# A change to a kernel

A Trainium2 kernel in raw Bass for eight cores. Each change is traced through the code before it is run; then its result is given, and at the end why.

## The inputs

From the reference program:

~~~python
kernel_name = 'mk_sandwich_d1_jaxref_1024_da24b4'
~~~

The reference program's inputs, by name, type and shape, before any split over the cores:

~~~text
L0_attn_input_sequence: float32 [16, 4096, 1024]
L0_attn_steps_raw: float32 [256]
L0_attn_G_raw: float32 [256]
L0_attn_A_raw: float32 [256]
L0_attn_B_mat: float32 [256, 1024, 2]
L0_attn_C_mat: float32 [1024, 256, 2]
L0_attn_D_vec: float32 [1024]
L0_ffn_w1: float32 [4096, 1024]
L0_ffn_b1: float32 [4096]
L0_ffn_w2: float32 [1024, 4096]
L0_ffn_b2: float32 [1024]
~~~

## The kernel

This version passes the check below. Parts that the changes do not touch are left out, as marked.

~~~python
import numpy as np
from contextlib import ExitStack
import concourse.bass as bass
import concourse.mybir as mybir
from concourse.bass_utils import run_bass_kernel_spmd
F32 = mybir.dt.float32
BF16 = mybir.dt.bfloat16
FP8 = mybir.dt.float8e4
AF = mybir.ActivationFunctionType
ALU = mybir.AluOpType
H = 1024
P = 256
HF = 4096
# ... lines 14 to 19 stand in the diff
        self.n = 0
        self.at = {}
        self.final = False
    def did(self, *name):
        self.n += 1
        if name:
            self.at[name] = self.n
        return self.n
# ... lines 28 to 37 left out
def build_program(nc: bass.Bass, L=4096, SEQS=2):
    NCH = L // T
    NU = NCH * SEQS
# ... lines 41 to 48 left out
    d_b1 = nc.dram_tensor("b1", [HF], F32, kind="ExternalInput").ap()
# ... lines 50 to 53 left out
    s_w1 = nc.dram_tensor("scr_w1", [8, 128, 8 * 512], FP8, kind="Internal").ap()
    es = ExitStack()
    with es:
        def sb(name, shape, dt):
            return es.enter_context(nc.sbuf_tensor(name, shape, dt))
        cB = sb("cB", [128, 8 * 512], BF16)
        cC = sb("cC", [128, 4 * H], BF16)
        gab = sb("gab", [128, 4 * T], F32)
        gG = sb("gG", [128, 4 * T], F32)
        drep = sb("drep", [128, H], BF16)
        b2rep = sb("b2rep", [128, H], F32)
        a2rep = sb("a2rep", [128, H], F32)
        b1col = sb("b1col", [128, 32], F32)
        a1col = sb("a1col", [128, 32], F32)
# ... lines 68 to 71 left out
        w1r = [sb(f"w1r{r}", [128, 8 * 512], FP8) for r in range(3)]
        w2r = sb("w2r", [128, 32 * H], FP8)
        gel = sb("gel", [128, 32 * T], BF16)
        XS = sb("xs", [128, NSLOT * H], F32)
# ... lines 76 to 78 left out
        n1fm = sb("n1fm", [128, 8 * T], BF16)
        n2fm = sb("n2fm", [128, 8 * T], BF16)
        n2tm = [sb(f"n2tm{r}", [128, H], BF16) for r in range(2)]
        U = sb("u", [128, 4 * T], F32)
        ys = sb("ys", [128, 4 * T], BF16)
# ... lines 84 to 89 left out
        wst = [sb(f"wst{r}", [128, H], F32) for r in range(3)]
# ... lines 91 to 94 left out
        dlc = [sb(f"dlc{s}", [128, 4], F32) for s in range(SEQS)]
        dls = [sb(f"dls{s}", [128, 4], F32) for s in range(SEQS)]
        pce = sb("pce", [128, 4], F32)
        pse = sb("pse", [128, 4], F32)
        tt1 = sb("tt1", [128, 4], F32)
# ... lines 100 to 105 stand in the diff
        pt = [p.ap().bitcast(BF16) for p in ptf]
        def sem(name):
            return es.enter_context(nc.semaphore(name))
        pe_done = sem("pe_done")
        dve_done = sem("dve_done")
        act_done = sem("act_done")
# ... lines 112 to 119 stand in the diff
        d_st = [sem(f"d_st{r}") for r in range(NSLOT)]
        d_t1 = sem("d_t1")
        d_t3 = [sem(f"d_t3{r}") for r in range(2)]
        E_, V_, A_, G_ = Tally(), Tally(), Tally(), Tally()
        stageF = gel.ap().bitcast(F32)
        bcF = w2r.ap().bitcast(F32)
# ... lines 126 to 146 stand in the diff
        PV = {"steps_raw": 0, "G_raw": 2, "A_raw": 4}
        for k, nme in enumerate(("steps", "S", "r2", "r", "rinv", "alpha", "tau", "cth", "s2th",
# ... lines 149 to 152 left out
        def pvh(nme, h):
            return pv[:, PV[nme] + h:PV[nme] + h + 1]
        def sp_program(e):
            def load_xl(v, i):
                k = 4 * v + i
                if k >= 6:
                    e.wait_ge(act_done, A_["ap", 1, (k - 2) // 4, (k - 2) % 4])
                e.dma_start(out=xl[k % 2][:, :], in_=dram_tile(d_x, v, i)).then_inc(d_xl[k % 2], 16)
            def load_xs(v, m):
                k = 4 * v + m
# ... lines 163 to 169 stand in the diff
                e.wait_ge(dve_done, V_["out", u, m])
                e.dma_start(out=dram_tile(d_out, u, m), in_=slot(u, m)).then_inc(d_st[k], 16)
# ... lines 172 to 178 stand in the diff
                    e.wait_ge(act_done, A_["wabs", back])
                src = (d_w1[j * 128:(j + 1) * 128, :] if j < 32 else
                       d_w2[(j - 32) // 4 * 128:((j - 32) // 4 + 1) * 128, (j % 4) * 1024:(j % 4 + 1) * 1024])
# ... lines 182 to 200 stand in the diff
                e.wait_ge(act_done, A_["ap", 2, v, m])
                if m == 0:
                    e.wait_ge(pe_done, E_["f1", v - 1, 31])
                e.dma_start(out=n2fm.ap().rearrange("q (k j) -> q k j", k=8)[:, :, m * 128:(m + 1) * 128],
                            in_=n2tm[m % 2][:, :], transpose=True).then_inc(d_t3[m % 2], 16)
# ... lines 206 to 208 left out
            e.dma_start(out=pool[0][4:6, 0:128], in_=d_A.rearrange("(h p) -> h p", p=128)).then_inc(d_par, 16)
# ... lines 210 to 270 stand in the diff
                store(u - 1, 2)
# ... lines 272 to 310 left out
        def gp_program(e):
# ... lines 312 to 331 left out
            e.tensor_tensor(pva("rinv"), pva("r2"), mhalf[:, :], ALU.pow).then_inc(gp_done, 1)
            G_.did("rinv")
            for m in range(4):
# ... lines 335 to 367 stand in the diff
                ln(4, u - 1, 3)
# ... lines 369 to 389 left out
        def pe_program(e):
# ... lines 391 to 415 left out
            def pump(n):
                for j in range(wn[0], min(64, wn[0] + n)):
                    e.wait_ge(*staged(j))
                    s = stage(j)
                    for h in range(2):
                        four([s[:, (4 * h + k) * 128:(4 * h + k + 1) * 128] for k in range(4)], "w", j, h)
                wn[0] = min(64, wn[0] + n)
            def t1(v, i):
                e.wait_ge(act_done, A_["ap", 1, v, i])
                eight([n1tm[:, i * H + k * 128:i * H + (k + 1) * 128] for k in range(8)], "t1", v, i)
# ... lines 426 to 435 stand in the diff
                elif v == 1:
                    e.wait_ge(dve_done, V_["mix", 0, b + 2])
                elif v >= 2:
                    e.wait_ge(act_done, A_["gelu", v - 2, 30 + b])
                    if v == 2:
                        e.wait_ge(dve_done, V_["a2rep"])
                for k in range(8):
                    mm = e.matmul(bps(v, b), cB[:, k * 512 + b * 128:k * 512 + (b + 1) * 128],
                                  n1fm[:, k * T:(k + 1) * T], start=(k == 0), stop=(k == 7))
# ... lines 445 to 460 stand in the diff
                                      ys[:, kb * T + m * 128:kb * T + (m + 1) * 128],
                                      cC[:, kb * H + ng * 512:kb * H + (ng + 1) * 512],
                                      start=(kb == 0), stop=(kb == 3))
                mm.then_inc(pe_done, 1)
                E_.did("c", v, m)
            def ffn1(u, hb):
                g = 8 * u + hb // 4
                hbq = hb % 4
                if hbq == 0:
# ... lines 470 to 486 stand in the diff
                for k in range(8):
                    mm = e.matmul(pb[hb % 2][:, :], w[:, k * 512 + hbq * 128:k * 512 + (hbq + 1) * 128],
# ... lines 489 to 494 stand in the diff
                        e.wait_ge(act_done, A_["gelu", u, 29])
                    if m >= 2:
                        e.wait_ge(dve_done, V_["evA", u, m - 2])
                    elif u + 1 < NU:
                        e.wait_ge(dve_done, V_["mix", u + 1, 2 + m])
# ... lines 500 to 503 left out
                for ng in range(2):
                    mm = e.matmul(pcm[m % 2][:, ng * 512:(ng + 1) * 512],
# ... lines 506 to 518 left out
            for ng in range(2):
                mm = e.matmul(pcm[1][:, ng * 512:(ng + 1) * 512], ys[0:1, 1024:1152], ys[0:1, ng * 512:(ng + 1) * 512],
# ... lines 521 to 523 left out
            for ng in range(2):
                mm = e.matmul(pcm[0][:, ng * 512:(ng + 1) * 512], pool[0][0:1, 128:256],
                              XS[0:1, 6 * H + ng * 512:6 * H + (ng + 1) * 512], start=True, stop=True)
            mm.then_inc(pe_done, 1)
# ... lines 528 to 530 left out
            def b_turn(t_, pbk):
                e.wait_ge(act_done, A_["b16", pbk])
# ... lines 533 to 579 stand in the diff
                    if m == 0 and hb == 20:
                        e.wait_ge(dve_done, V_["dia"])
                        e.wait_ge(act_done, A_["gelu", 0, 31])
                        for ng in range(2):
                            mm = e.matmul(pb[ng][:, :], wst[1][:, 0:128], wst[0][:, ng * 512:(ng + 1) * 512],
                                          start=True, stop=True)
                        mm.then_inc(pe_done, 1)
# ... lines 587 to 606 left out
        def act_program(e):
            wn = [0]
            def pump(n):
                for j in range(wn[0], min(64, wn[0] + n)):
# ... lines 611 to 625 stand in the diff
                        e.activation(dst, ptf[BANK.get(("w", j, h), 0)][:, :].rearrange("q (k j) -> q k j", k=4), AF.Sign,
# ... lines 627 to 637 left out
            def t1_out(v, i):
                e.wait_ge(pe_done, E_["t1", v, i])
                e.copy(n1fm.ap().rearrange("q (k j) -> q k j", k=8)[:, :, i * 128:(i + 1) * 128],
                       pt[BANK.get(("t1", v, i), 0)].rearrange("q (k j) -> q k j", k=8)).then_inc(act_done, 1)
                A_.did("evac", "t1", v, i)
            def b_out(k):
                e.wait_ge(pe_done, E_["cB", k])
                e.copy(cB.ap().rearrange("q (k j) -> q k j", k=8)[:, :, k * 128:(k + 1) * 128],
                       pt[BANK.get(("cB", k), 0)].rearrange("q (k j) -> q k j", k=8)).then_inc(act_done, 1)
                A_.did("evac", "cB", k)
# ... lines 648 to 652 left out
            def b_scale(h):
                e.wait_ge(dve_done, V_["fscale"])
                e.wait_ge(d_BC[0], 32)
                e.activation(n2fm[:, h * 2048:(h + 1) * 2048], bcF[:, h * 2048:(h + 1) * 2048], AF.Identity,
                             scale=pvh("fscale", h)).then_inc(act_done, 1)
                A_.did("b16", h)
            def apply(L_, v, m, dst, src):
                k = 4 * (L_ - 1) + m
                e.wait_ge(gp_done, G_["ln", L_, v, m])
                e.activation(dst, src, AF.Identity, scale=rsn[:, 2 * k:2 * k + 1],
                             bias=rsn[:, 2 * k + 1:2 * k + 2]).then_inc(act_done, 1)
                A_.did("ap", L_, v, m)
            def n1(v, i):
                if v >= 1:
                    e.wait_ge(dve_done, V_["mix", v - 1, i])
                apply(1, v, i, n1tm[:, i * H:(i + 1) * H], slot(0, i) if v == 0 else xl[(4 * v + i) % 2][:, :])
            def n2(v, m):
# ... lines 670 to 673 left out
                elif m >= 2:
                    e.wait_ge(pe_done, E_["t3", 0, m - 2])
                elif v == 1:
                    e.wait_ge(pe_done, E_["t3", 0, m + 2])
                apply(2, v, m, n2tm[m % 2][:, :], slot(v, m))
            def mixed(v, m):
# ... lines 680 to 689 stand in the diff
            e.wait_ge(dve_done, V_["pv"])
            e.activation(pva("steps"), pva("steps_raw"), AF.Sigmoid).then_inc(act_done, 1)
            A_.did("sig")
            e.wait_ge(pe_done, E_["drep"])
            e.copy(drep[:, :], pcm[1][:, :]).then_inc(act_done, 1)
            A_.did("drep")
            e.wait_ge(dve_done, V_["tanhin"])
            e.activation(pva("alpha"), pva("tmpb"), AF.Tanh, scale=1.0 / 1.99).then_inc(act_done, 1)
            A_.did("tanh")
            e.wait_ge(pe_done, E_["b2rep"])
            e.copy(b2rep[:, :], pcm[0][:, :]).then_inc(act_done, 1)
# ... lines 701 to 746 stand in the diff
            if NU > 2:
                n1(2, 0)
# ... lines 749 to 797 left out
        def dve_program(e):
            sn = [0]
            M, A, S = ALU.mult, ALU.add, ALU.subtract
            def after(mark):
                e.wait_ge(dve_done, mark)
            def tt(out, in0, in1, op, *name):
                if V_.n:
                    e.wait_ge(dve_done, V_.n)
                e.tensor_tensor(out, in0, in1, op).then_inc(dve_done, 1)
                return V_.did(*name)
            def ts(out, in0, s1, s2, op0, op1, *name):
                if V_.n:
                    e.wait_ge(dve_done, V_.n)
                e.tensor_scalar(out, in0, s1, s2, op0, op1).then_inc(dve_done, 1)
                return V_.did(*name)
            def cp(out, in_, *name):
                if V_.n:
                    e.wait_ge(dve_done, V_.n)
                e.tensor_copy(out, in_).then_inc(dve_done, 1)
                return V_.did(*name)
# ... lines 818 to 832 left out
            def wabs(*js):
                for j in js:
                    e.wait_ge(pe_done, E_["w", j, 1])
                    e.tensor_reduce(a2acc[:, j - 32:j - 31], stage(j), mybir.AxisListType.X, A,
                                    apply_absolute_value=True).then_inc(dve_done, 1)
                    V_.did("wabs", j)
# ... lines 839 to 854 left out
            def stats1(v, i):
                k = 4 * v + i
                if v == 0:
                    e.wait_ge(d_xs[k], 16)
                    stats(1, v, i, slot(0, i))
                else:
                    e.wait_ge(d_xl[k % 2], 16 * (k // 2 - 1))
                    stats(1, v, i, xl[k % 2])
            def n2fm_in(v, m):
                evac(n2fm.ap().rearrange("q (k j) -> q k j", k=8)[:, :, m * 128:(m + 1) * 128], "t3", v, m)
            def dterm(v, i):
                if v == 0:
                    e.wait_ge(pe_done, E_["t1", 0, i])
                elif i == 0:
                    e.wait_ge(d_t1, 64 * v)
                e.tensor_tensor(n1tm[:, i * H:(i + 1) * H], drep[:, :], n1tm[:, i * H:(i + 1) * H], M).then_inc(dve_done, 1)
                V_.did("dt", v, i)
# ... lines 872 to 875 left out
            def umul(v, b):
                e.wait_ge(pe_done, E_["bu", v, b])
                if b >= 2 or v >= 1:
                    after(V_["ys", v if b >= 2 else v - 1, (b + 2) % 4])
                hp = b % 2
                e.tensor_tensor(u1(b), bps(v, b), gab[:, hp * T:(hp + 1) * T], M).then_inc(dve_done, 1)
# ... lines 882 to 887 stand in the diff
                e.tensor_tensor_scan(u1(b), u1(b), u1(b), dlc[s][:, b:b + 1], A, ALU.bypass).then_inc(dve_done, 1)
                V_.did("sc1", v, b)
                after(V_["u", v, b])
                e.tensor_tensor_scan(u2(b), u2(b), u2(b), dls[s][:, b:b + 1], A, ALU.bypass).then_inc(dve_done, 1)
                V_.did("sc2", v, b)
                after(V_["sc1", v, b])
                e.tensor_copy(pce[:, b:b + 1], u1(b)[:, T - 1:T]).then_inc(dve_done, 1)
# ... lines 895 to 908 left out
            def carry(v):
                s = v % SEQS
                tt(tt1[:, :], cAT[:, :], pce[:, :], M)
                tt(tt2[:, :], cST[:, :], pse[:, :], M)
                tt(tt3[:, :], cAT[:, :], pse[:, :], M)
                tt(tt4[:, :], cBT[:, :], pce[:, :], M)
                tt(dlc[s][:, :], tt1[:, :], tt2[:, :], A)
                tt(dls[s][:, :], tt3[:, :], tt4[:, :], S)
            def mix(v, m):
# ... lines 918 to 925 stand in the diff
                    after(V_["out", v - 2, 2 + m])
                elif v >= 1:
                    after(V_["x1", v - 1, (2, 1, 0, 3)[m]])
                e.tensor_tensor(q[:, :], pcm[m % 2][:, :], n1tm[:, m * H:(m + 1) * H], A).then_inc(dve_done, 1)
                after(V_.did("mix", v, m))
                stats(3, v, m, q)
            def x1(v, m):
                k = 4 * v + m
                e.wait_ge(d_xs[k % NSLOT], 16 * (k // NSLOT + 1))
                e.wait_ge(act_done, A_["ap", 3, v, m])
                e.tensor_tensor(slot(v, m), slot(v, m), pool[PIX[m]][:, :], A).then_inc(dve_done, 1)
                after(V_.did("x1", v, m))
                stats(2, v, m, slot(v, m))
# ... lines 939 to 998 left out
            mul("w2cr", "w2cr", "steps")
            mul("w2cr", "w2cr", "rinv")
# ... lines 1001 to 1008 stand in the diff
            big2 = pool[1].ap()
            ms(gab[:, 0:1], 1.0)
            ms(gab[:, T:T + 1], 1.0)
            ms(gab[:, 2 * T:2 * T + 1], 0.0)
            ms(gab[:, 3 * T:3 * T + 1], 0.0)
# ... lines 1014 to 1021 stand in the diff
                t1v = big[:, 0:4 * n].rearrange("q (k h t) -> q k h t", k=2, h=2)
                t2v = big2[:, 0:4 * n].rearrange("q (k h t) -> q k h t", k=2, h=2)
                e.wait_ge(dve_done, V_.n)
                e.tensor_tensor(tt1[:, 0:2], g4[:, 1, :, w_ - 1], pva("ns2"), M).then_inc(dve_done, 1)
# ... lines 1026 to 1029 left out
                e.tensor_tensor(t2v[:, 1, :, :], g4[:, 0, :, 1:1 + n], bw.to_broadcast([128, 2, n]), M).then_inc(dve_done, 1)
                V_.did()
                after(b0)
                e.tensor_tensor(t2v[:, 0, :, :], g4[:, 1, :, 1:1 + n],
                                tt1[:, 0:2].unsqueeze(2).to_broadcast([128, 2, n]), M).then_inc(dve_done, 1)
                V_.did()
# ... lines 1036 to 1054 stand in the diff
            tt(cAT[:, 0:2], tt1[:, 0:2], tt2[:, 0:2], S)
            tt(tt1[:, 0:2], bt, a1, M)
            tt(tt2[:, 0:2], at, b1, M)
            tt(cBT[:, 0:2], tt1[:, 0:2], tt2[:, 0:2], A)
            cp(cAT[:, 2:4], cAT[:, 0:2])
# ... lines 1060 to 1143 stand in the diff
            tt(a2v[:, :, 0], a2v[:, :, 0], a2v[:, :, 1], A)
            ts(a2col[:, :], a2v[:, :, 0], 1.0 / HF, None, M, ALU.bypass)
# ... lines 1146 to 1275 left out
~~~

## The check

Each version is built for the chip and then run in the instruction-level simulator with its race detector on. The run must end, and the outputs must be finite and agree with the reference within bounds. A version can fail by a data race, a semaphore race, a deadlock, NaN or inf, wrong values, a read of memory that it has not written, or a refusal by the build. The simulator fills memory that was never written with NaN and refuses most reads of bytes that still belong to an earlier tile.

## Change 1, to the kernel above

~~~diff
--- before.py
+++ after.py
@@ -14,6 +14,7 @@
 T = 512
 EPS = 1e-5
 NSLOT = 7
+HT = 256
 SCRATCH = 1024
 class Tally:
     def __init__(self):
@@ -100,6 +101,7 @@
         tt2 = sb("tt2", [128, 4], F32)
         tt3 = sb("tt3", [128, 4], F32)
         tt4 = sb("tt4", [128, 4], F32)
+        one = [sb(f"one{k}", [128, 2], F32) for k in range(3)]
         pb = [es.enter_context(nc.psum_tensor(f"pb{r}", [128, 512], F32)) for r in range(2)]
         pcm = [es.enter_context(nc.psum_tensor(f"pc{r}", [128, 1024], F32)) for r in range(2)]
         ptf = [es.enter_context(nc.psum_tensor(f"pt{r}", [128, 512], F32)) for r in range(2)]
@@ -112,8 +114,8 @@
         gp_done = sem("gp_done")
         d_par = sem("d_par")
         d_BC = [sem("d_B"), sem("d_C")]
-        d_wst = [sem(f"d_wst{r}") for r in range(12)]
-        d_w1w = [sem(f"d_w1w{r}") for r in range(3)]
+        d_wst = [sem(f"d_wst{r}") for r in range(20)]
+        d_w1w = [sem(f"d_w1w{r}") for r in range(8)]
         d_w1s = [sem(f"d_w1r{r}") for r in range(3)]
         d_xl = [sem(f"d_xl{r}") for r in range(2)]
         d_xs = [sem(f"d_xs{r}") for r in range(NSLOT)]
@@ -126,21 +128,29 @@
         slots8 = XS.ap().bitcast(FP8)
         BANK = {}
         def stage(j):
+            if j < 16:
+                return stageF[:, (j % 8) * H:(j % 8 + 1) * H]
             if j < 32:
-                return stageF[:, (j % 8) * H:(j % 8 + 1) * H]
-            return wst[j % 4][:, :] if j % 4 < 3 else pool[2][:, :]
+                return bcF[:, (j % 8) * H:(j % 8 + 1) * H]
+            return wst[j % 4][:, :] if j % 4 < 3 else XS[:, 6 * H:7 * H]
         def staged(j):
-            return (d_wst[j % 8], 16 * (j // 8 + 1)) if j < 32 else (d_wst[8 + j % 4], 16 * ((j - 32) // 4 + 1))
+            if j < 32:
+                return d_wst[j // 16 * 8 + j % 8], 16 * (j // 8 % 2 + 1)
+            return d_wst[16 + j % 4], 16 * ((j - 32) // 4 + 1)
         def turned(p):
-            return slots8[:, (4 + p % 3) * 4 * H:(5 + p % 3) * 4 * H]
+            return w1r[p - 3].ap() if 3 <= p < 6 else slots8[:, (4 + p % 3) * 4 * H:(5 + p % 3) * 4 * H]
         def by_dve(j):
-            return j >= 32 and j % 2 == 0
+            return j >= 40 and j % 2 == 0
         def slot(u, m):
             k = (4 * u + m) % NSLOT
             return XS[:, k * H:(k + 1) * H]
         def dram_tile(d, u, m):
             c, s = u // SEQS, u % SEQS
             return d[s, c * T + m * 128:c * T + (m + 1) * 128, :]
+        def bhalf(b):
+            return pcm[b // 2][:, (b % 2) * 512:(b % 2) * 512 + HT]
+        def fhalf(hb):
+            return pb[hb % 2][:, 0:HT]
         def bps(v, b):
             return pcm[b % 2][:, 0:512] if v == 1 else pb[b % 2][:, :]
         PIX = (0, 1, 0, 2)
@@ -163,7 +173,12 @@
                 if k >= NSLOT:
                     e.wait_ge(d_st[k % NSLOT], 16 * (k // NSLOT))
                 elif k >= 4:
-                    e.wait_ge(d_w1w[k - 4], 16 * len(range(k - 4, 8, 3)))
+                    e.wait_ge(pe_done, E_["f1a", 31])
+                    e.wait_ge(d_w1w[k - 4], 16)
+                    if k < 6:
+                        e.wait_ge(d_w1w[k + 2], 16)
+                    else:
+                        e.wait_ge(act_done, A_["wabs", 63])
                 e.dma_start(out=slot(v, m), in_=dram_tile(d_x, v, m)).then_inc(d_xs[k % NSLOT], 16)
             def store(u, m):
                 k = (4 * u + m) % NSLOT
@@ -172,7 +187,12 @@
             def load_w(j):
                 back = j - 8 if j < 32 else j - 4
                 if j == 35:
-                    e.wait_ge(dve_done, V_["x1", 0, 3])
+                    e.wait_ge(pe_done, E_["f1a", 11])
+                    e.wait_ge(d_w1w[2], 16)
+                elif 16 <= j < 20:
+                    e.wait_ge(act_done, A_["b16", 1])
+                elif 20 <= j < 24:
+                    e.wait_ge(pe_done, E_["cC", 3, 1])
                 elif j >= 36 and by_dve(back):
                     e.wait_ge(dve_done, V_["wabs", back])
                 elif 8 <= j < 32 or j >= 36:
@@ -182,19 +202,22 @@
                 e.dma_start(out=stage(j), in_=src).then_inc(staged(j)[0], 16)
             def keep_w1(p):
                 e.wait_ge(act_done, A_["wsgn", 4 * p + 3, 1])
-                e.dma_start(out=s_w1[p, :, :], in_=turned(p)).then_inc(d_w1w[p % 3], 16)
+                e.dma_start(out=s_w1[p, :, :], in_=turned(p)).then_inc(d_w1w[p], 16)
             def load_w1(n):
                 if n >= 8 * NU:
                     return
                 if n >= 3:
                     e.wait_ge(pe_done, E_["f1", (n - 3) // 8, ((n - 3) % 8) * 4 + 3])
+                if n < 3:
+                    e.wait_ge(pe_done, E_["f1a", 4 * n + 15])
+                    e.wait_ge(d_w1w[n + 3], 16)
                 if n < 8:
-                    e.wait_ge(d_w1w[n % 3], 16 * (n // 3 + 1))
+                    e.wait_ge(d_w1w[n], 16)
                 e.dma_start(out=w1r[n % 3][:, :], in_=s_w1[n % 8, :, :]).then_inc(d_w1s[n % 3], 16)
             def turn1(w, i):
                 e.wait_ge(act_done, A_["ap", 1, w, i])
                 if i == 0:
-                    e.wait_ge(pe_done, E_["bu", w - 1, 3])
+                    e.wait_ge(pe_done, E_["bu", w - 1, 3] if w >= 2 else E_["bu", 0, 1, 3])
                 e.dma_start(out=n1fm.ap().rearrange("q (k j) -> q k j", k=8)[:, :, i * 128:(i + 1) * 128],
                             in_=n1tm[:, i * H:(i + 1) * H], transpose=True).then_inc(d_t1, 16)
             def turn3(v, m):
@@ -210,61 +233,69 @@
             e.dma_start(out=pool[0][32:64, 0:128], in_=d_b1.rearrange("(a p) -> a p", p=128)).then_inc(d_par, 16)
             e.dma_start(out=pool[2][0:1, :], in_=d_D[None, :]).then_inc(d_par, 16)
             e.dma_start(out=XS[0:1, 6 * H:7 * H], in_=d_b2[None, :]).then_inc(d_par, 16)
-            for m in range(4):
-                load_xs(0, m)
+            load_xs(0, 0)
+            load_xs(0, 1)
+            load_w(0)
+            load_w(1)
             for h in range(2):
                 e.dma_start(out=bcF[:, h * 2048:(h + 1) * 2048],
                             in_=d_B[h * 128:(h + 1) * 128, :, :].rearrange("p h t -> p (h t)")).then_inc(d_BC[0], 16)
-            for j in range(8):
+            for j in range(2, 6):
                 load_w(j)
             e.dma_start(out=bcF[:, 4096:8192].rearrange("p (db qt) -> p db qt", db=8),
                         in_=d_C.rearrange("(db p) q t -> p db (q t)", p=128)).then_inc(d_BC[1], 16)
+            load_w(6)
+            load_w(7)
+            load_xs(0, 2)
+            load_xs(0, 3)
             for j in range(8, 32):
                 load_w(j)
                 if j % 4 == 3 and j >= 11:
                     keep_w1((j - 11) // 4)
-                if j >= 27 and j < 30:
-                    load_w1(j - 27)
-            if NU > 1:
-                load_xl(1, 0)
-                load_xl(1, 1)
-            for j in range(32, 64):
-                if j == 35:
-                    keep_w1(6)
+                if j in (20, 21):
+                    load_xl(1, j - 20)
+            load_w(32)
+            load_w(33)
+            load_w(34)
+            keep_w1(6)
+            load_w(35)
+            load_w1(0)
+            keep_w1(7)
+            load_w(36)
+            load_w1(1)
+            load_w(37)
+            load_w1(2)
+            load_w(38)
+            load_w(39)
+            turn1(1, 0)
+            turn1(1, 1)
+            load_xl(1, 2)
+            load_xl(1, 3)
+            load_xs(1, 0)
+            load_xs(1, 1)
+            for j in range(40, 64):
                 load_w(j)
-                if j == 35:
-                    keep_w1(7)
-                if j in (36, 39, 44, 49, 54, 59):
-                    load_w1((36, 39, 44, 49, 54, 59).index(j) + 3)
-                if j == 38 and NU > 1:
-                    load_xl(1, 2)
-                if j == 39 and NU > 1:
-                    load_xl(1, 3)
-                if j in (40, 41, 45, 46) and NU > 1:
-                    turn1(1, (40, 41, 45, 46).index(j))
-                if j in (45, 46, 47) and NU > 1:
-                    load_xs(1, j - 45)
-            for n in (9, 10):
+                if j in (43, 46, 49, 52, 55):
+                    load_w1((43, 46, 49, 52, 55).index(j) + 3)
+                if j in (44, 45):
+                    turn1(1, j - 42)
+            for n in range(8, 11):
                 load_w1(n)
-            if NU > 2:
-                load_xl(2, 0)
-                load_xl(2, 1)
-                load_xl(2, 2)
-                load_xl(2, 3)
-                turn1(2, 0)
-                turn1(2, 1)
-            if NU > 1:
-                turn3(1, 0)
-                turn3(1, 1)
-            if NU > 2:
-                turn1(2, 2)
-                turn1(2, 3)
-            if NU > 1:
-                turn3(1, 2)
+            load_xs(1, 2)
+            load_xl(2, 0)
+            load_xl(2, 1)
+            load_xl(2, 2)
+            load_xl(2, 3)
+            turn1(2, 0)
+            turn1(2, 1)
+            turn3(1, 0)
+            turn3(1, 1)
+            turn1(2, 2)
+            turn1(2, 3)
+            turn3(1, 2)
             store(0, 0)
-            if NU > 1:
-                load_xs(1, 3)
-                turn3(1, 3)
+            load_xs(1, 3)
+            turn3(1, 3)
             store(0, 1)
             for u in range(1, NU):
                 v, w = u + 1, u + 2
@@ -335,33 +366,30 @@
                 ln(1, 0, m)
             ln(3, 0, 0)
             ln(3, 0, 1)
+            ln(2, 0, 0)
+            ln(2, 0, 1)
+            ln(1, 1, 0)
+            ln(1, 1, 1)
             ln(3, 0, 2)
-            ln(2, 0, 0)
             ln(3, 0, 3)
-            ln(2, 0, 1)
             ln(2, 0, 2)
             ln(2, 0, 3)
-            if NU > 1:
-                for i in range(4):
-                    ln(1, 1, i)
-                ln(3, 1, 0)
-                ln(3, 1, 1)
-                ln(2, 1, 0)
-                ln(3, 1, 2)
-                ln(3, 1, 3)
-            if NU > 2:
-                ln(1, 2, 0)
-                ln(1, 2, 1)
-            if NU > 1:
-                ln(2, 1, 1)
-                ln(2, 1, 2)
+            ln(1, 1, 2)
+            ln(1, 1, 3)
+            ln(3, 1, 0)
+            ln(3, 1, 1)
+            ln(2, 1, 0)
+            ln(3, 1, 2)
+            ln(3, 1, 3)
+            ln(1, 2, 0)
+            ln(1, 2, 1)
+            ln(2, 1, 1)
+            ln(2, 1, 2)
             ln(4, 0, 0)
-            if NU > 2:
-                ln(1, 2, 2)
-                ln(1, 2, 3)
+            ln(1, 2, 2)
+            ln(1, 2, 3)
             ln(4, 0, 1)
-            if NU > 1:
-                ln(2, 1, 3)
+            ln(2, 1, 3)
             ln(4, 0, 2)
             for u in range(1, NU):
                 v, w = u + 1, u + 2
@@ -426,10 +454,21 @@
             def t3(v, m):
                 e.wait_ge(act_done, A_["ap", 2, v, m])
                 eight([n2tm[m % 2][:, k * 128:(k + 1) * 128] for k in range(8)], "t3", v, m)
+            def b_half(h, b):
+                if b == 0:
+                    e.wait_ge(act_done, A_["evac", "t1", 0, 2 * h + 1])
+                    e.wait_ge(act_done, A_["evac", "cB", 3])
+                if h == 1 and b % 2 == 0:
+                    e.wait_ge(dve_done, V_["mix", 0, b // 2])
+                elif b == 0:
+                    e.wait_ge(act_done, A_["b2rep"])
+                for k in range(8):
+                    mm = e.matmul(bhalf(b), cB[:, k * 512 + b * 128:k * 512 + (b + 1) * 128],
+                                  n1fm[:, k * T + h * HT:k * T + (h + 1) * HT], start=(k == 0), stop=(k == 7))
+                mm.then_inc(pe_done, 1)
+                E_.did("bu", 0, h, b)
             def b_group(v, b):
-                if b == 0 and v == 0:
-                    e.wait_ge(act_done, A_["evac", "t1", 0, 3])
-                elif b == 0:
+                if b == 0:
                     e.wait_ge(d_t1, 64 * v)
                 if b >= 2:
                     e.wait_ge(dve_done, V_["u", v, b - 2])
@@ -445,16 +484,16 @@
                 mm.then_inc(pe_done, 1)
                 E_.did("bu", v, b)
             def c_tile(v, m):
-                if m == 0:
+                if v == 0:
+                    e.wait_ge(dve_done, V_["ysh", m // 2, 3])
+                elif m == 0:
                     e.wait_ge(dve_done, V_["ys", v, 3])
-                if m >= 2:
+                if v >= 1 and m >= 2:
                     e.wait_ge(dve_done, V_["mix", v, m - 2])
                 elif v >= 2:
                     e.wait_ge(dve_done, V_["evA", v - 2, 2 + m])
                 elif v == 1:
                     e.wait_ge(dve_done, V_["u", 1, 2 + m])
-                else:
-                    e.wait_ge(act_done, A_["b2rep"])
                 for kb in range(4):
                     for ng in range(2):
                         mm = e.matmul(pcm[m % 2][:, ng * 512:(ng + 1) * 512],
@@ -470,17 +509,11 @@
                     e.wait_ge(d_w1s[g % 3], 16 * (g // 3 + 1))
                 if hb >= 2:
                     e.wait_ge(act_done, A_["gelu", u, hb - 2])
-                elif u == 0:
-                    e.wait_ge(dve_done, V_["u", 0, 2 + hb])
                 elif u + 1 < NU:
                     e.wait_ge(dve_done, V_["u", u + 1, 2 + hb])
-                elif u >= 2:
+                else:
                     e.wait_ge(act_done, A_["gelu", u - 1, 30 + hb])
-                else:
-                    e.wait_ge(dve_done, V_["a2rep"])
-                if hb == 0 and u == 0:
-                    e.wait_ge(dve_done, V_["evac", "t3", 0, 3])
-                elif hb == 0:
+                if hb == 0:
                     e.wait_ge(d_t3[0], 32 * u)
                     e.wait_ge(d_t3[1], 32 * u)
                 w = w1r[g % 3]
@@ -489,6 +522,35 @@
                                   n2fm[:, k * T:(k + 1) * T], start=(k == 0), stop=(k == 7))
                 mm.then_inc(pe_done, 1)
                 E_.did("f1", u, hb)
+            def ffn1a(hb):
+                p, hbq = hb // 4, hb % 4
+                e.wait_ge(act_done, A_["wsgn", hb, 1])
+                if hb >= 2:
+                    e.wait_ge(act_done, A_["gelua", hb - 2])
+                if hb == 0:
+                    e.wait_ge(dve_done, V_["evac", "t3", 0, 1])
+                w = turned(p)
+                for k in range(8):
+                    mm = e.matmul(fhalf(hb), w[:, k * 512 + hbq * 128:k * 512 + (hbq + 1) * 128],
+                                  n2fm[:, k * T:k * T + HT], start=(k == 0), stop=(k == 7))
+                mm.then_inc(pe_done, 1)
+                E_.did("f1a", hb)
+            def ffn1b(hb):
+                g, hbq = hb // 4, hb % 4
+                if hbq == 0:
+                    e.wait_ge(d_w1s[g % 3], 16 * (g // 3 + 1))
+                if hb >= 2:
+                    e.wait_ge(act_done, A_["gelu", 0, hb - 2])
+                else:
+                    e.wait_ge(act_done, A_["gelua", 30 + hb])
+                if hb == 0:
+                    e.wait_ge(dve_done, V_["evac", "t3", 0, 3])
+                w = w1r[g % 3]
+                for k in range(8):
+                    mm = e.matmul(fhalf(hb), w[:, k * 512 + hbq * 128:k * 512 + (hbq + 1) * 128],
+                                  n2fm[:, k * T + HT:(k + 1) * T], start=(k == 0), stop=(k == 7))
+                mm.then_inc(pe_done, 1)
+                E_.did("f1", 0, hb)
             def ffn2(u, m, hb):
                 if hb == 0:
                     if m == 0:
@@ -533,47 +595,44 @@
                 eight([bview[:, pbk, hb * 128:(hb + 1) * 128, t_] for hb in range(8)], "cB", t_ * 2 + pbk)
             t1(0, 0)
             t1(0, 1)
-            b_turn(0, 0)
-            b_turn(0, 1)
-            t1(0, 2)
-            t1(0, 3)
-            b_turn(1, 0)
-            b_turn(1, 1)
-            for b in range(2):
-                b_group(0, b)
-            pump(8)
+            pump(2)
+            for k in range(4):
+                b_turn(k // 2, k % 2)
+            for b in range(4):
+                b_half(0, b)
+            pump(4)
             e.wait_ge(d_BC[1], 16)
             for kphi in range(4):
                 for h in range(2):
                     four([cview[:, 4 * h + db, (kphi % 2) * 128:(kphi % 2 + 1) * 128, kphi // 2] for db in range(4)],
                          "cC", kphi, h)
-            pump(2)
-            b_group(0, 2)
-            pump(2)
-            b_group(0, 3)
-            pump(8)
+            pump(6)
             c_tile(0, 0)
             c_tile(0, 1)
-            pump(1)
-            c_tile(0, 2)
-            pump(1)
-            c_tile(0, 3)
             pump(2)
             t3(0, 0)
-            pump(3)
             t3(0, 1)
-            pump(3)
+            pump(2)
+            t1(0, 2)
+            t1(0, 3)
+            for hb in range(32):
+                ffn1a(hb)
+                if hb < 16 or hb % 2 == 0:
+                    pump(1)
+                if hb in (17, 18, 19, 20):
+                    b_half(1, hb - 17)
+                if hb in (29, 31):
+                    c_tile(0, 2 + (29, 31).index(hb))
             t3(0, 2)
-            pump(2)
             t3(0, 3)
             for hb in range(32):
-                ffn1(0, hb)
-                pump(1)
-                if NU > 1:
-                    if hb in (15, 16, 18, 20):
-                        b_group(1, (15, 16, 18, 20).index(hb))
-                    if hb in (27, 28, 30, 31):
-                        c_tile(1, (27, 28, 30, 31).index(hb))
+                ffn1b(hb)
+                if hb % 4 != 3:
+                    pump(1)
+                if hb in (8, 9, 11, 13):
+                    b_group(1, (8, 9, 11, 13).index(hb))
+                if hb in (27, 28, 30, 31):
+                    c_tile(1, (27, 28, 30, 31).index(hb))
             for m in range(4):
                 for hb in range(32):
                     ffn2(0, m, hb)
@@ -611,15 +670,16 @@
                     for h in range(2):
                         if j < 32:
                             p, hbq = j // 4, j % 4
-                            if hbq == 0 and p >= 3 and h == 0:
-                                e.wait_ge(d_w1w[p % 3], 16 * (p // 3))
+                            if hbq == 0 and p >= 6 and h == 0:
+                                e.wait_ge(pe_done, E_["f1a", 4 * p - 21])
+                                e.wait_ge(d_w1w[p - 6], 16)
                             elif j < 12 and hbq == 0 and h == 0:
                                 e.wait_ge(pe_done, E_["b2rep"])
                             dst = turned(p).rearrange("q (k j) -> q k j", k=8)[:, 4 * h:4 * h + 4, hbq * 128:(hbq + 1) * 128]
                         else:
                             db, q = (j - 32) // 4, j % 4
                             if j == 32 and h == 0:
-                                e.wait_ge(pe_done, E_["cC", 3, 1])
+                                e.wait_ge(act_done, A_["wabs", 31])
                             dst = w2r.ap().rearrange("q (b d) -> q b d", b=32)[:, q * 8 + 4 * h:q * 8 + 4 * h + 4,
                                                                              db * 128:(db + 1) * 128]
                         e.wait_ge(pe_done, E_["w", j, h])
@@ -680,10 +740,20 @@
                 apply(3, v, m, pool[PIX[m]][:, :], pool[PIX[m]][:, :])
             def last(u, m):
                 apply(4, u, m, pool[m % 2][:, :], pool[m % 2][:, :])
+            def gelu_half(h, hb):
+                if h == 0:
+                    e.wait_ge(pe_done, E_["f1a", hb])
+                    e.wait_ge(act_done, A_["wabs", max(15, hb)])
+                else:
+                    e.wait_ge(pe_done, E_["f1", 0, hb])
+                e.activation(gel[:, hb * T + h * HT:hb * T + (h + 1) * HT], fhalf(hb), AF.Gelu, bias=b1col[:, hb:hb + 1],
+                             scale=a1col[:, hb:hb + 1]).then_inc(act_done, 1)
+                if h == 0:
+                    A_.did("gelua", hb)
+                else:
+                    A_.did("gelu", 0, hb)
             def gelu(u, hb):
                 e.wait_ge(pe_done, E_["f1", u, hb])
-                if u == 0:
-                    e.wait_ge(act_done, A_["wabs", 24 + hb // 4])
                 e.activation(gel[:, hb * T:(hb + 1) * T], pb[hb % 2][:, :], AF.Gelu, bias=b1col[:, hb:hb + 1],
                              scale=a1col[:, hb:hb + 1]).then_inc(act_done, 1)
                 A_.did("gelu", u, hb)
@@ -701,46 +771,51 @@
             A_.did("b2rep")
             n1(0, 0)
             n1(0, 1)
-            b_scale(0)
             t1_out(0, 0)
             t1_out(0, 1)
+            pump(2)
+            b_scale(0)
             b_scale(1)
-            n1(0, 2)
-            n1(0, 3)
-            b_out(0)
-            b_out(1)
-            t1_out(0, 2)
-            t1_out(0, 3)
-            b_out(2)
-            b_out(3)
-            pump(8)
+            for k in range(4):
+                b_out(k)
+            pump(4)
             for k in range(4):
                 for h in range(2):
                     c_out(k, h)
-            pump(12)
+            pump(6)
             mixed(0, 0)
             pump(1)
             mixed(0, 1)
-            pump(3)
+            pump(1)
+            n2(0, 0)
+            n2(0, 1)
+            pump(2)
+            n1(0, 2)
+            n1(0, 3)
+            t1_out(0, 2)
+            t1_out(0, 3)
+            for hb in range(32):
+                if hb < 16:
+                    pump(1)
+                gelu_half(0, hb)
+                if hb >= 16 and hb % 2 == 0:
+                    pump(1)
+                if hb in (13, 14):
+                    n1(1, hb - 13)
             mixed(0, 2)
-            n2(0, 0)
             mixed(0, 3)
-            n2(0, 1)
-            pump(3)
             n2(0, 2)
-            pump(3)
             n2(0, 3)
-            pump(2)
             for hb in range(32):
-                gelu(0, hb)
-                pump(1)
-                if NU > 1:
-                    if hb in (5, 6, 10, 11):
-                        n1(1, (5, 6, 10, 11).index(hb))
-                    if hb == 29:
-                        mixed(1, 0)
-                    if hb == 31:
-                        mixed(1, 1)
+                gelu_half(1, hb)
+                if hb % 4 != 3:
+                    pump(1)
+                if hb in (1, 2):
+                    n1(1, 1 + hb)
+                if hb == 29:
+                    mixed(1, 0)
+                if hb == 31:
+                    mixed(1, 1)
             if NU > 1:
                 mixed(1, 2)
                 mixed(1, 3)
@@ -882,6 +957,37 @@
                 V_.did("u1", v, b)
                 e.tensor_tensor(u2(b), bps(v, b), gab[:, (2 + hp) * T:(3 + hp) * T], M).then_inc(dve_done, 1)
                 V_.did("u", v, b)
+            def umul_half(h, b):
+                e.wait_ge(pe_done, E_["bu", 0, h, b])
+                if h == 1:
+                    after(V_["ysh", 0, b])
+                hp = b % 2
+                for k in range(2):
+                    e.tensor_tensor(uh(k, b), bhalf(b), gab[:, (2 * k + hp) * T + h * HT:(2 * k + hp) * T + (h + 1) * HT],
+                                    M).then_inc(dve_done, 1)
+                    V_.did("uh", h, b)
+            def uh(k, b):
+                return U[:, (4 * k + b) * HT:(4 * k + b + 1) * HT]
+            def tail_half(h, b):
+                hp = b % 2
+                after(V_["uh", h, b])
+                for k, (d0, pe_) in enumerate(((dlc[0], pce), (dls[0], pse))):
+                    e.tensor_tensor_scan(uh(k, b), uh(k, b), uh(k, b), (pe_ if h else d0)[:, b:b + 1], A,
+                                         ALU.bypass).then_inc(dve_done, 1)
+                    V_.did("sch", k)
+                for k, pe_ in enumerate((pce, pse)):
+                    after(V_["sch", k])
+                    e.tensor_copy(pe_[:, b:b + 1], uh(k, b)[:, HT - 1:HT]).then_inc(dve_done, 1)
+                    V_.did("peh", k)
+                for k in range(2):
+                    after(V_["peh", k])
+                    e.tensor_tensor(uh(k, b), uh(k, b), gG[:, (2 * k + hp) * T + h * HT:(2 * k + hp) * T + (h + 1) * HT],
+                                    M).then_inc(dve_done, 1)
+                    V_.did()
+                after(V_.n)
+                e.tensor_tensor(ys[:, b * T + h * HT:b * T + (h + 1) * HT], uh(0, b), uh(1, b), A).then_inc(dve_done, 1)
+                V_.did("ysh", h, b)
+                V_.at["ys", 0, b] = V_.n
             def tail(v, b):
                 s, hp = v % SEQS, b % 2
                 after(V_["u1", v, b])
@@ -918,8 +1024,6 @@
                 q = pool[PIX[m]]
                 e.wait_ge(pe_done, E_["c", v, m])
                 after(V_["dt", v, m])
-                if v == 1 and m == 3:
-                    e.wait_ge(act_done, A_["wabs", 63])
                 if m == 2:
                     after(V_["x1", v, 0])
                 elif v >= 2 and m < 2:
@@ -1001,8 +1105,6 @@
             mul("ss2", "steps", "s2th")
             ts(pva("ns2"), pva("s2th"), -1.0, None, M, ALU.bypass)
             mul("rc", "rinv", "cth")
-            stats1(0, 2)
-            stats1(0, 3)
             g4 = gab.ap().rearrange("q (k h t) -> q k h t", k=2, h=2)
             e.wait_ge(pe_done, E_["b2rep"])
             big = pool[0].ap()
@@ -1014,8 +1116,7 @@
             tt(g4[:, 0, :, 1], pva("rc"), pva("rc"), ALU.max)
             cp(g4[:, 1, :, 1], pva("rinv"))
             after(V_.n)
-            w_ = 2
-            while w_ < T:
+            def extend(w_):
                 n = min(w_ - 1, T - w_)
                 cw = g4[:, 0, :, w_ - 1:w_]
                 bw = g4[:, 1, :, w_ - 1:w_]
@@ -1036,19 +1137,61 @@
                 after(V_.n)
                 e.tensor_tensor(g4[:, :, :, w_:w_ + n], t1v, t2v, A).then_inc(dve_done, 1)
                 V_.did()
-                w_ = w_ + n
+                return w_ + n
+            tab = gG.ap().rearrange("q (k h t) -> q k h t", k=2, h=2)
             scw = pool[2].ap()
-            for h in range(2):
-                rb = pvh("r", h).to_broadcast([128, T])
-                e.tensor_tensor_scan(scw[:, h * T:(h + 1) * T], rb, rb, pvh("rinv", h), M, ALU.bypass).then_inc(dve_done, 1)
-                V_.did()
-            tab = U.ap().rearrange("q (k h t) -> q k h t", k=2, h=2)
-            for k in range(2):
-                tt(tab[:, k, :, :], g4[:, k, :, :], scw.rearrange("q (h t) -> q h t", h=2), M)
-            for k in range(2):
-                tt(tab[:, k, :, :], tab[:, k, :, :], scw.rearrange("q (h t) -> q h t", h=2), M)
+            scv = scw[:, 0:2 * HT].rearrange("q (h t) -> q h t", h=2)
+            def powers(z):
+                after(V_.n)
+                for h in range(2):
+                    rb = pvh("r", h).to_broadcast([128, HT])
+                    e.tensor_tensor_scan(scw[:, h * HT:(h + 1) * HT], rb, rb, one[2][:, h:h + 1] if z else pvh("rinv", h),
+                                         M, ALU.bypass).then_inc(dve_done, 1)
+                    V_.did()
+                cp(one[2][:, :], scv[:, :, HT - 1])
+                for k in range(2):
+                    tt(tab[:, k, :, z * HT:(z + 1) * HT], g4[:, k, :, z * HT:(z + 1) * HT], scv, M)
+                for k in range(2):
+                    tt(tab[:, k, :, z * HT:(z + 1) * HT], tab[:, k, :, z * HT:(z + 1) * HT], scv, M)
+            def weigh(z):
+                for h in range(2):
+                    Ah = gG[:, h * T + z * HT:h * T + (z + 1) * HT]
+                    Bh = gG[:, (2 + h) * T + z * HT:(2 + h) * T + (z + 1) * HT]
+                    ts(big[:, 0:HT], Ah, pvh("steps", h), None, M, ALU.bypass)
+                    ts(big2[:, 0:HT], Ah, pvh("w2cr", h), None, M, ALU.bypass)
+                    after(V_.n)
+                    e.scalar_tensor_tensor(Ah, Bh, pvh("w2cr", h), big[:, 0:HT], M, A).then_inc(dve_done, 1)
+                    V_.did()
+                    after(V_.n)
+                    e.scalar_tensor_tensor(Bh, Bh, pvh("ss2", h), big2[:, 0:HT], M, S).then_inc(dve_done, 1)
+                    V_.did()
+            w_ = 2
+            while w_ <= HT:
+                w_ = extend(w_)
+            powers(0)
+            cp(one[0][:, :], tab[:, 0, :, 1])
+            cp(one[1][:, :], tab[:, 1, :, 1])
+            weigh(0)
+            e.wait_ge(act_done, A_["drep"])
+            dterm(0, 0)
+            dterm(0, 1)
+            after(V_.n)
+            for b in range(4):
+                umul_half(0, b)
+            for b in range(4):
+                tail_half(0, b)
+            stats1(0, 2)
+            stats1(0, 3)
+            mix(0, 0)
+            mix(0, 1)
+            x1(0, 0)
+            x1(0, 1)
+            extend(w_)
+            n2fm_in(0, 0)
+            n2fm_in(0, 1)
+            powers(1)
             at, bt = tab[:, 0, :, T - 1], tab[:, 1, :, T - 1]
-            a1, b1 = tab[:, 0, :, 1], tab[:, 1, :, 1]
+            a1, b1 = one[0][:, :], one[1][:, :]
             tt(tt1[:, 0:2], at, a1, M)
             tt(tt2[:, 0:2], bt, b1, M)
             tt(tt2[:, 0:2], tt2[:, 0:2], pva("s2th"), M)
@@ -1060,84 +1203,48 @@
             cp(cBT[:, 2:4], cBT[:, 0:2])
             tt(cST[:, 0:2], cBT[:, 0:2], pva("s2th"), M)
             cp(cST[:, 2:4], cST[:, 0:2])
-            for h in range(2):
-                Ah, Bh = tab[:, 0, h, :], tab[:, 1, h, :]
-                G1h, G2h = gG[:, h * T:(h + 1) * T], gG[:, (2 + h) * T:(3 + h) * T]
-                ts(big[:, 0:T], Ah, pvh("steps", h), None, M, ALU.bypass)
-                after(V_.n)
-                e.scalar_tensor_tensor(G1h, Bh, pvh("w2cr", h), big[:, 0:T], M, A).then_inc(dve_done, 1)
-                V_.did()
-                ts(big2[:, 0:T], Ah, pvh("w2cr", h), None, M, ALU.bypass)
-                after(V_.n)
-                e.scalar_tensor_tensor(G2h, Bh, pvh("ss2", h), big2[:, 0:T], M, S).then_inc(dve_done, 1)
-                V_.did()
-            e.wait_ge(act_done, A_["drep"])
-            for i in range(4):
-                dterm(0, i)
+            weigh(1)
+            dterm(0, 2)
+            dterm(0, 3)
             after(V_.n)
-            umul(0, 0)
-            umul(0, 1)
-            tail(0, 0)
-            umul(0, 2)
-            tail(0, 1)
-            umul(0, 3)
-            tail(0, 2)
-            tail(0, 3)
-            mix(0, 0)
-            mix(0, 1)
-            x1(0, 0)
+            for b in range(4):
+                umul_half(1, b)
+                tail_half(1, b)
+            carry(0)
+            stats1(1, 0)
+            stats1(1, 1)
             mix(0, 2)
-            x1(0, 1)
             mix(0, 3)
             x1(0, 2)
             x1(0, 3)
-            carry(0)
-            for m in range(4):
-                n2fm_in(0, m)
-            if NU > 1:
-                stats1(1, 0)
-                stats1(1, 1)
-            wabs(32, 34)
-            if NU > 1:
-                stats1(1, 2)
-            wabs(36)
-            if NU > 1:
-                stats1(1, 3)
-            wabs(38, 40)
-            wabs(42)
-            if NU > 1:
-                for i in range(4):
-                    dterm(1, i)
-                umul(1, 0)
-            wabs(44)
-            if NU > 1:
-                umul(1, 1)
-            wabs(46)
-            if NU > 1:
-                tail(1, 0)
-                umul(1, 2)
-            wabs(48, 50)
-            if NU > 1:
-                tail(1, 1)
-                umul(1, 3)
+            n2fm_in(0, 2)
+            n2fm_in(0, 3)
+            stats1(1, 2)
+            stats1(1, 3)
+            wabs(40, 42)
+            for i in range(4):
+                dterm(1, i)
+            wabs(44, 46)
+            umul(1, 0)
+            umul(1, 1)
+            tail(1, 0)
+            wabs(48)
+            umul(1, 2)
+            tail(1, 1)
+            wabs(50)
+            umul(1, 3)
+            tail(1, 2)
             wabs(52)
-            if NU > 1:
-                tail(1, 2)
-            wabs(54)
-            if NU > 1:
-                tail(1, 3)
-                carry(1)
-            wabs(56, 58)
-            if NU > 1:
-                mix(1, 0)
+            tail(1, 3)
+            carry(1)
+            wabs(54, 56, 58)
+            mix(1, 0)
             wabs(60)
-            if NU > 1:
-                mix(1, 1)
+            mix(1, 1)
             wabs(62)
-            if NU > 1:
-                x1(1, 0)
-                mix(1, 2)
-                mix(1, 3)
+            x1(1, 0)
+            mix(1, 2)
+            mix(1, 3)
             e.wait_ge(act_done, A_["wabs", 63])
             a2v = a2acc.ap().rearrange("q (d c) -> q d c", c=4)
             tt(a2v[:, :, 0:2], a2v[:, :, 0:2], a2v[:, :, 2:4], A)
~~~

### Trace

Step 1. The diff in its order.
- Constants and buffers: adds `HT = 256` and `one[0..2]`. `d_wst` grows to 20 semaphores, `d_w1w` to 8.
- `stage`, `staged`, `turned`, `by_dve`: W1 tiles 16 to 31 stage in `bcF`, tiles with j%4==3 from 35 on stage in XS slot 6, `turned(3..5)` is `w1r`, and DVE takes abs sums from j=40. Adds `bhalf` (pcm) and `fhalf` (pb).
- SP helpers: new waits in `load_xs`, `load_w`, `load_w1`, `turn1`. The SP main order is rewritten.
- GpSimd: new `ln` order.
- PE: `b_half`, `ffn1a`, `ffn1b`, `c_tile` by halves, new main order.
- ACT: `pump` waits, `gelu_half`, new main order.
- DVE: `umul_half`, `tail_half`, tables in gG by halves, new main order.

Step 2. Staging. Tiles 0..15 use `gel` through `stageF`: 8 × 1024 fp32 fills 8192. Tiles 16..19 land in `bcF[0:4096]`, where raw B lay. `load_w` waits `A_["b16", 1]`, after both `b_scale` reads. Tiles 20..23 land on raw C and wait `E_["cC", 3, 1]`. Tile 24 waits `wabs` 16. Semaphores: j=0 gives index 0 at 16, j=15 index 7 at 32, j=16 index 8 at 16, j=31 index 15 at 32, j=32 index 16 at 16. These agree with `range(20)`. The first sign write into `w2r` (j=32) waits `wabs` 31, so the alias with `bcF` closes.

Step 3. Turned W1. p=0,1,2 lie in XS slots 4,5,6, p=3,4,5 in `w1r[0..2]`, p=6,7 in slots 4,5 again. Is p=6 written while p=0 is read? ACT waits `E_["f1a", 4 * p - 21]`: f1a 3 for p=6, f1a 7 for p=7, plus `d_w1w[p - 6]`. Both are the last readers. `load_w1(0)` overwrites `w1r[0]` after f1a 15 and `d_w1w[3]`; n=2 waits f1a 23 and `d_w1w[5]`. Tile 35 enters slot 6 after f1a 11 and `d_w1w[2]`. `load_xs(1, 2)` (k=6) waits `wabs` 63, the last user of slot 6. No overlap is left.

Step 4. Pump totals. PE: 2+4+6+2+2 = 16, then 16 in ffn1a for hb<16, 8 at even hb 16..30, and 24 in ffn1b: 64. ACT: 2+4+6+1+1+2 = 16, then 16, 8 and 24: 64. DVE `wabs` takes 40, 42, … 62, twelve tiles, as `by_dve` says.

Step 5. PSUM. `bhalf(0..3)` occupies columns 0:256 of four separate banks of pcm (512 fp32 each, as the Trainium skill's PSUM page gives a bank). `c_tile(0, 0)` and `c_tile(0, 1)` wait `ysh 0,3`, after every `umul_half(0, b)` read. `b_half(1, 0)` waits mix 0,0 and `b_half(1, 2)` waits mix 0,1. `b_half(0, 0)` waits the ACT mark `b2rep`, which is later than `drep`. No bank has two users at once.

Step 6. Tables. `extend` from w_=2 goes 3, 5, 9, 17, 33, 65, 129, 257 and stops. The later `extend(257)` has n = min(256, 255) = 255, so `big` holds 1020 of 1024. `powers(0)` starts from `rinv`, and `one[2]` keeps r^255, so `powers(1)` begins at r^256. `one[0]` and `one[1]` are copied before `weigh(0)` overwrites column 1. `at`, `bt` are read before `weigh(1)`. In `tail_half(1, b)` the scan starts from `pce` or `pse`, whose rewrite waits `sch`. The values continue the full scan.

Step 7. The first-half FFN loop across engines. PE runs `ffn1a(hb)`, then possibly `pump(1)`, then at hb 17..20 `b_half(1, hb - 17)`. `ffn1a` waits `A_["gelua", hb - 2]`. ACT runs `pump(1)`, `gelu_half(0, hb)`, and then:
`if hb in (13, 14): n1(1, hb - 13)`.
First trip, hb=0: PE does f1a 0 and tile 16, ACT signs tile 16 and does gelua 0. At hb=12, ACT waits for tile 28, which PE transposes after f1a 12, which needs gelua 10. That trip runs.

Step 8. Trip hb=13: ACT finishes gelua 13 and issues `n1(1, 0)`. It waits `V_["mix", 0, 0]`, which DVE reaches, and then `apply` waits `gp_done` for `G_["ln", 1, 1, 0]`. What produces that statistic? The only printed producer for layer 1, v=1, tile 0 is DVE's `stats1(1, 0)`. The body of `ln` is left out; the printed flow gives it nothing else to normalise from.

Step 9. Where does `stats1(1, 0)` stand on DVE? The order is:
`for b in range(4): umul_half(1, b); tail_half(1, b)`, then `carry(0)`, then `stats1(1, 0)`.
`umul_half(1, 0)` waits `E_["bu", 0, 1, 0]`. That mark comes from `b_half(1, 0)`, placed on PE after `ffn1a(17)`. `ffn1a(17)` waits gelua 15, and `ffn1a(16)` before it waits gelua 14. ACT issues gelua 14 only after `n1(1, 0)`, and gelua 15 only after `n1(1, 1)`.

Step 10. Can any queue slip past? The Trainium skill's PSUM page gives ScalarE and VectorE strict FIFO queues, and its TensorE page keeps MATMULs in program order with only weight loads pulled ahead. So ACT cannot run gelua 14 past the waiting `n1`, DVE cannot run `stats1` past `umul_half(1, 0)`, and PE cannot run `b_half(1, 0)` past ffn1a 16. The ring is ACT `n1(1, 0)` → GpSimd ln(1,1,0) → DVE stats1(1,0) → DVE umul_half(1,0) → PE b_half(1,0) → PE ffn1a(16) → ACT gelua 14, which stands behind `n1(1, 0)`. It closes on every schedule.

Step 11. Does GpSimd break it? Its order has ln(1,1,0) after ln(2,0,1) and before ln(3,0,2), so it reaches ln(1,1,0) and stands there. SP's `load_xl(1, 0)` is issued after load_w(20) and lands; the input is not what is missing. SP later stops too, as `load_w1(1)` needs f1a 19.

Step 12. Remaining places, briefly. `n1(1, 2)` and `n1(1, 3)` come in the second loop, after mixed(0, 2) and mixed(0, 3), and DVE's `stats1(1, 2)` follows `n2fm_in(0, 3)`, which needs t3 before ffn1b; that order is consistent. `ffn1b` on pb waits gelua 30 and 31. No race was found in the work before the stop.

Step 13. Weighing. The only fault found is the ring of steps 8 to 10, independent of timing, and it stands before any output is written. The sole unseen link is the wait inside `ln`. The forecast is a hang with ACT at n1(1,0), PE at ffn1a 16 and DVE at umul_half(1,0).

Verdict before the run: it deadlocks (chance of passing: 4 in 100).

### Result

The version deadlocked.

~~~text
DeadlockException: Deadlock detected!
simulate(): machine quiescent with 5 timeline(s) still parked — deadlock:
  Core 0: ACT waits for PL, PL waits for DVE, DVE waits for PE, PE waits for ACT.
  Core 0: ACT is stuck at I-16237 (EventSemaphore, just before kernel.py:722): gp_done (Sem103) is 28 and must be >= 31. PL I-19215 (TensorScalarPtr, kernel.py:348) would add 1, but comes 2 instructions after I-19213, where PL is stuck; 743 more instructions would add to it.
  Core 0: PL is stuck at I-19213 (EventSemaphore, just before kernel.py:348): dve_done (Sem101) is 207 and must be >= 252. DVE I-11826 (TensorTensor, kernel.py:966) would add 1, but comes 2 instructions after I-11824, where DVE is stuck; 1819 more instructions would add to it.
  Core 0: DVE is stuck at I-11824 (EventSemaphore, just before kernel.py:966): pe_done (Sem100) is 106 and must be >= 113. PE I-752 (Matmult, kernel.py:441) would add 1, but comes 4 instructions after I-748, where PE is stuck; 786 more instructions would add to it.
  Core 0: PE is stuck at I-748 (EventSemaphore, just before kernel.py:441): act_done (Sem102) is 134 and must be >= 136. ACT I-16238 (Activation, kernel.py:722) would add 1, but comes 1 instruction after I-16237, where ACT is stuck; 867 more instructions would add to it.
  Core 0: SP is stuck at I-18189 (EventSemaphore, just before kernel.py:205): act_done (Sem102) is 134 and must be >= 142. ACT I-16238 (Activation, kernel.py:722) would add 1, but comes 1 instruction after I-16237, where ACT is stuck; 867 more instructions would add to it.
~~~

## Trying a fix

Steps 8 to 10 found this ring. ACT's gp_done wait (28, needs 31) is n1(1, 0), PL's dve_done wait (207, needs 252) is ln(1, 1, 0), DVE's 106 against 113 is umul_half(1, 0), and PE's 134 against 136 is ffn1a(16). Both early stats1 calls must precede umul_half(1, 0).

~~~diff
--- before.py
+++ after.py
@@ -1190,4 +1190,6 @@
             n2fm_in(0, 0)
             n2fm_in(0, 1)
+            stats1(1, 0)
+            stats1(1, 1)
             powers(1)
             at, bt = tab[:, 0, :, T - 1], tab[:, 1, :, T - 1]
@@ -1212,6 +1214,4 @@
                 tail_half(1, b)
             carry(0)
-            stats1(1, 0)
-            stats1(1, 1)
             mix(0, 2)
             mix(0, 3)
~~~

The moved stats1 calls need load_xl(1, 0) and load_xl(1, 1), which SP issues behind loads 20 and 21 without waiting for the first-half FFN. DVE's statistics keep their order, which matches GpSimd's ln order, and powers(1) still waits for V_.n. The printed waits of the second loop recount without a ring. The main risk is a race or a count fault beyond the old stop, in left-out lines such as the PSUM bank waits. Chance of passing: 66 in 100.

The patched version passed the check.

The run confirms that the ring is gone, and the check finds no second fault behind it; the patched version was not run on a chip. Both `stats1` calls were needed ahead of `umul_half(1, 0)`. Given up: DVE's `powers(1)` and second-half work now stand behind two statistics. "PE's 134 against 136 is ffn1a(16)" is false: `ffn1a(16)` gives 109, but PE stopped at 106, before tile 31. No other printed place needs mending.

## Why change 1 failed

The rule, from the code's queue order: a wait must not stand ahead of work that its producer chain needs. Before the change every `b_group(0, b)` and `c_tile(0, m)` was issued ahead of the FFN loop, so the statistics of the next tiles hung on no later trip. A chip would hang too: the Trainium skill's PSUM page gives ScalarE and VectorE strict FIFO queues and matmuls in program order.

The trace in hindsight. Steps 8 to 10 decided it.

Step 13, "PE at ffn1a 16", is false: PE stood before tile 31's first group of transposes and waited for what is likely tile 30's first sign, since `n1(1, 0)` would be one count and that sign the next. Step 10's edge from `ffn1a(16)` to gelua 14 exists but is not reached.

Step 11, "SP later stops too, as `load_w1(1)` needs f1a 19", is false: SP's wait counts to tile 31's second sign, so it is `keep_w1(7)`, earlier in its order.

Step 8 leaned on the left-out body of `ln`; Pool's own wait for DVE in the message settles that doubt. The bank waits of the transposes are left out too, and PE stood before such a transpose group, so step 13's "sole unseen link" does not hold; the patched version passed with them.

To carry over. When work is moved into a software-pipelined loop over several in-order queues, take each wait that was added or moved, or whose producers were moved, follow those producers through the other queues, and check that none of them stands behind work which needs something later on the waiting queue.
